# A change to a kernel

A Trainium2 kernel in Tile. Each change is traced through the code before it is run; then its result is given, and at the end why.

## The reference

~~~python
import numpy as np
import jax
import jax.numpy as jnp
def _softmax(x, axis=-1):
    return jax.nn.softmax(x, axis=axis)
def _gelu(x):
    return jax.nn.gelu(x, approximate=True)
def _silu(x):
    return jax.nn.silu(x)
def _sigmoid(x):
    return jax.nn.sigmoid(x)
def _layernorm(x, axis=-1, eps=1e-5):
    m = jnp.mean(x, axis=axis, keepdims=True)
    v = jnp.var(x, axis=axis, keepdims=True)
    return (x - m) / jnp.sqrt(v + eps)
def _scatter_add(tgt, idx, src, axis=0):
    return tgt.at[idx].add(src)
def _segment_sum(src, seg, n):
    return jax.ops.segment_sum(src, seg, n)
kernel_name = 'mk_adj_resnorm_d1_adj_256_13a3ee'
def setup_inputs(seed: int = 0):
    np.random.seed(seed)
    _w = jnp.asarray
    def _rec_inputs():
        import jax
        import jax.numpy as jnp
        _gk = jax.random.key(seed)
        x = 7.22e-05 + 1 * jax.random.normal(jax.random.fold_in(_gk, 1), (8, 4096, 256), jnp.float32)
        _w = (1.0 + jnp.arange(4096, dtype=jnp.float32)) ** -0.5
        _w = _w / _w.mean()
        _pij = jnp.clip(0.00195312 * _w[:, None] * _w[None, :], 0.0, 1.0)
        _a = jax.random.uniform(jax.random.fold_in(_gk, 2), (4096, 4096)) < _pij
        _a = jnp.logical_or(_a, jnp.swapaxes(_a, -1, -2))
        _a = jnp.logical_or(_a, jnp.eye(4096, dtype=bool))
        _af = _a.astype(jnp.float32)
        _af = _af * jax.random.uniform(jax.random.fold_in(_gk, 3), (4096, 4096), jnp.float32, 0.05, 0.119748)
        adj = _af
        return x, adj
    x, adj = _rec_inputs()
    def _L0_gnn_setup():
        import jax, jax.numpy as jnp
        import numpy as np
        B, N, F_IN, F_OUT = (8, 4096, 256, 256)
        key = jax.random.key(seed)
        k1, k2, k3 = jax.random.split(key, 3)
        H = jax.random.normal(k1, (B, N, F_IN), dtype=jnp.float32)
        W = jax.random.normal(k2, (F_IN, F_OUT), dtype=jnp.float32) * (1.0 / np.sqrt(F_IN))
        A = jax.random.normal(k3, (N, N), dtype=jnp.float32) * (1.414 * np.sqrt(2.0 / (N + N)))
        return {'H': H, 'W': W, 'A': A}
    _L0_gnn_all = _L0_gnn_setup()
    _L0_gnn_in = {k: v for k, v in _L0_gnn_all.items() if k in ('W', )}
    del _L0_gnn_all
    return {
        "x": x,
        "adj": adj,
        "L0_gnn_W": _L0_gnn_in["W"],
    }
def reference(x, adj, L0_gnn_W):
    import jax
    import jax.numpy as jnp
    def _L0_gnn_ref(H, W, A):
        import jax, jax.numpy as jnp
        import numpy as np
        B, N, F_IN, F_OUT = (8, 4096, 256, 256)
        HW = jnp.einsum('bnf,fo->bno', H, W)
        A_norm = jax.nn.relu((A + A.T) * 0.5)
        D = jnp.sum(A_norm, axis=1)
        D_safe = jnp.where(D > 0, D, 1.0)
        d_inv_sqrt = jnp.where(D > 0, D_safe ** (-0.5), 0.0)
        DAD = d_inv_sqrt[:, None] * A_norm * d_inv_sqrt[None, :]
        L_norm = jnp.eye(N, dtype=H.dtype) - DAD
        out = jnp.einsum('nm,bmo->bno', L_norm, HW)
        return jax.nn.relu(out)
    x = _layernorm(x + _L0_gnn_ref(x, L0_gnn_W, adj), axis=-1)
    return x
~~~

## The kernel

This version passes the check below. Parts that the changes do not touch are left out, as marked.

~~~python
from contextlib import ExitStack, nullcontext
from itertools import chain, groupby
import concourse.bass as bass
import concourse.tile as tile
from concourse import mybir
from concourse.masks import make_identity
from concourse._compat import with_exitstack
F32 = mybir.dt.float32
AF = mybir.ActivationFunctionType
ALU = mybir.AluOpType
AX = mybir.AxisListType
BF16 = mybir.dt.bfloat16
I32 = mybir.dt.int32
U32 = mybir.dt.uint32
U8 = mybir.dt.uint8
KINDS = [15, 1, 4, 2, 8, 16, 64, 32, 128, 240, 51, 204, 60, 195, 0]
SEQ = [*range(1, 10), 0, *range(10, 16)]
HUBS = [2] * 16
CAPS = [
    [3, 4, 3, 3, 3, 2, 3, 3, 2, 3, 3, 3, 3, 3, 11],
    [3, 3, 3, 3, 3, 3, 3, 2, 2, 2, 2, 2, 3, 3, 6],
    [3, 3, 3, 3, 2, 2, 2, 2, 3, 3, 2, 2, 2, 2, 4],
# ... lines 23 to 36 left out
FIRST = [
# ... lines 38 to 62 left out
):
    nc = tc.nc
    B, N, F = x.shape
    FO = w.shape[1]
    P = 128
    S = 512
    A = S // P
    NS = N // S
    NB = N // P
    FC = F // P
    G = B * FO
    NU = NB // 2
    Q = 64
    E = 32
    QU = P // E
    NE = 2 * QU
    HOLD = 10
    RING = 12
    REACH = 5
    LONG = 28
    EPS = 1e-5
    NK = len(KINDS)
    L = 64
    mid = KINDS.index(16), KINDS.index(51)
    NL = NK - 1
    def blocks(u):
        return min(2, NB - 1 - 2 * u)
    def upto_tile(u, ks):
        return max((FIRST[u][k] + CAPS[u][k] + 1) // 2 for k in ks)
    tiles = [upto_tile(u, range(NK)) for u in range(NU)]
    def owners(u, t):
        kinds_at = [k for k in range(NK) for s in (2 * t, 2 * t + 1) if FIRST[u][k] <= s < FIRST[u][k] + CAPS[u][k]]
        masks = [KINDS[k] or 255 for k in kinds_at]
        if all(m & (m - 1) == 0 for m in masks):
            return ALONE
        both = blocks(u) == 2
        return max(2 if both and m & 15 and m >> QU else int(m & 15 == 0) for m in masks)
    ALONE = 3
# ... lines 101 to 103 left out
    const = ctx.enter_context(tc.tile_pool(name="const", bufs=1))
    dram = ctx.enter_context(tc.tile_pool(name="dram", bufs=1, space=bass.MemoryType.DRAM))
    ident = const.tile([P, P], F32, name="ident")
    make_identity(nc, ident)
    w_sb = const.tile([P, FC, FO], F32, name="w_sb")
    nc.scalar.dma_start(w_sb, w.rearrange("(c p) o -> p c o", p=P))
    uses = const.tile([P, NB, N // E], U8, name="uses")
    part = const.tile([P, NB, NS], F32, name="part")
    neg_half = const.tile([P, NB], F32, name="neg_half")
    nc.vector.memset(neg_half, -0.5)
    e = const.tile([P, NB], F32, name="e")
    r = const.tile([P, NB], F32, name="r")
    minus_r = const.tile([P, NB], F32, name="minus_r")
    a_dram = dram.tile([N + 1, N], F32, name="a_dram")
    g_dram = dram.tile([N + 1, G], F32, name="g_dram")
    zero = const.tile([NB, P], F32, name="zero")
# ... lines 120 to 122 left out
    psum = ctx.enter_context(tc.tile_pool(name="psum", bufs=4, space=bass.MemoryType.PSUM))
    ipool = ctx.enter_context(tc.tile_pool(name="ipool", bufs=2))
    lists = {}
    lower = const.tile([P, P], BF16, name="lower")
    ones = const.tile([P, P], BF16, name="ones")
# ... lines 128 to 131 left out
    iota_q = const.tile([P, P], F32, name="iota_q")
# ... lines 133 to 135 left out
    iota_p = const.tile([P, 1], F32, name="iota_p")
# ... lines 137 to 139 left out
    jval = const.tile([P, NB], F32, name="jval")
# ... lines 141 to 143 left out
    carry = const.tile([P, NL, NB], BF16, name="carry")
    nc.vector.memset(carry, 1.0)
    nc.vector.memset(carry[:, :, 0:1], 0.0)
    kinds = const.tile([P, NL], F32, name="kinds")
    limit = const.tile([P, NU, NL], F32, name="limit")
    base = const.tile([P, NU, NL], F32, name="base")
# ... lines 150 to 153 left out
    group_of = const.tile([P, NU, max(map(len, alone))], BF16, name="group_of")
    nc.vector.memset(group_of, 0.0)
    flags = []
    def constants(u):
        with tc.issue_after(flags[-1]):
            set_constants(u)
    def set_constants(u):
        for k in range(NL):
            nc.gpsimd.memset(limit[:, u, k : k + 1], float(CAPS[u][k] * L))
            nc.gpsimd.memset(base[:, u, k : k + 1], float(FIRST[u][k] * L + 1))
        for n, t in enumerate(alone[u]):
            for i in range(2):
                for k in range(1, 1 + NE):
                    if FIRST[u][k] <= 2 * t + i < FIRST[u][k] + CAPS[u][k]:
                        g = QU * (2 * u + 1) + KINDS[k].bit_length() - 1
                        nc.gpsimd.memset(group_of[i * L : (i + 1) * L, u, n : n + 1], float(g))
    own = const.tile([P, NE, 2], F32, name="own")
# ... lines 171 to 174 left out
    chained = const.tile([P, NE], F32, name="chained")
    nc.vector.memset(chained, 1.0)
    nc.vector.memset(chained.rearrange("p (b k) -> p b k", b=2)[:, :, 0:1], 0.0)
    over = const.tile([P, NU], F32, name="over")
    plan = {}
    def scan(tot, low, n, name):
        incl = ipool.tile([P, n], F32, tag=f"incl{n}", name=f"incl_{name}", bufs=1)
        nc.vector.tensor_tensor_scan(
            incl, carry.rearrange("p k m -> p (k m)")[:, :n], tot, 0.0, ALU.mult, ALU.add
        )
        pos = ipool.tile([P, n], F32, tag=f"pos{n}", name=f"pos_{name}", bufs=1)
        nc.vector.tensor_sub(pos, incl, tot)
        nc.vector.tensor_add(pos, pos, low)
        return pos, incl
    def patterns(u):
        def t(shape, name, dtype=F32, **kw):
            return ipool.tile(shape, dtype, tag=name, name=f"{name}_{u}", **kw)
        def weave(out, pairs_of, by):
            nc.vector.scalar_tensor_tensor(out, pairs_of[:, :, 1], by, pairs_of[:, :, 0], ALU.mult, ALU.add)
# ... lines 194 to 207 left out
        two = t([P, QU, NB], "two", bufs=1)
# ... lines 209 to 212 left out
        nc.vector.scalar_tensor_tensor(pat, four[:, 1], 16.0, four[:, 0], ALU.mult, ALU.add)
        nc.vector.tensor_scalar(two, two, 1.0, None, ALU.min)
        ones_q = t([P, 2, NB], "ones_q", bufs=1)
        weave(ones_q, two.rearrange("p (b h) m -> p b h m", h=2), 4.0)
        quarter = t([P, NB], "quarter", bufs=1)
        nc.vector.scalar_tensor_tensor(quarter, ones_q[:, 1], 16.0, ones_q[:, 0], ALU.mult, ALU.add)
        nc.vector.tensor_scalar(four, four, 1.0, None, ALU.min)
        block = t([P, NB], "block", bufs=1)
        nc.vector.scalar_tensor_tensor(block, four[:, 1], 2.0, four[:, 0], ALU.mult, ALU.add)
# ... lines 222 to 232 left out
    def count(u, tot, low):
        kind = plan[u][1].rearrange("p k m -> p (k m)")
        nc.tensor.matmul(tot, lhsT=ones, rhs=kind, start=True, stop=True)
        nc.tensor.matmul(low, lhsT=lower, rhs=kind, start=True, stop=True)
    def place(u, tot, low):
        pat, kind = plan[u]
# ... lines 239 to 241 left out
        total = ipool.tile([P, NL], F32, tag="total", name=f"total_{u}", bufs=1)
        nc.vector.tensor_copy(total, incl.rearrange("p (k m) -> p k m", k=NL)[:, :, NB - 1])
        free = ipool.tile([P, NL], F32, tag="free", name=f"free_{u}", bufs=1)
        nc.vector.tensor_tensor(free, total, limit[:, u], ALU.min)
        nc.vector.tensor_add(free, free, base[:, u])
        ends = ipool.tile([P, NL], F32, tag="ends", name=f"ends_{u}", bufs=1)
        nc.vector.tensor_add(ends, base[:, u], limit[:, u])
        upper = ipool.tile([P, NL], F32, tag="upper", name=f"upper_{u}", bufs=1)
        nc.vector.tensor_copy(upper, limit[:, u])
        nc.vector.tensor_tensor(total, total, limit[:, u], ALU.max)
        upto = ipool.tile([P, 3, NE], F32, tag="upto", name=f"upto_{u}", bufs=1)
        nc.vector.tensor_copy(upto[:, 0], limit[:, u, singles])
        off = ipool.tile([P, 3, NE], F32, tag="off", name=f"off_{u}", bufs=1)
        nc.vector.tensor_copy(off[:, 0], base[:, u, singles])
        wants = ipool.tile([P, NE], F32, tag="wants", name=f"wants_{u}", bufs=1)
        reach = ipool.tile([P, NE], F32, tag="reach", name=f"reach_{u}", bufs=1)
        def offer(s, chain, to):
            def by(a):
                return a.rearrange("p (b r i) -> p " + chain, b=2, r=2)
            def each(a):
                a = a.rearrange("p (b i) -> p b i", b=2) if chain == "b i r" else a
                return a.unsqueeze(len(a.shape))
            has, shift, then = upto[:, s], off[:, s + 1], upto[:, s + 1]
            left, end, all_ = each(free[:, to]), each(ends[:, to]), by(reach)
            n = all_.shape[-1]
            first = (slice(None),) * (len(all_.shape) - 1)
            if n == 2:
                nc.vector.tensor_sub(reach, total[:, singles], has)
# ... lines 270 to 287 left out
        fits = ipool.tile([P, NL, NB], F32, tag=f"incl{NL * NB}", name=f"fits_{u}", bufs=1)
# ... lines 289 to 291 left out
        step = ipool.tile([P, 2, NE], F32, tag="step", name=f"step_{u}", bufs=1)
        nc.vector.tensor_sub(step, off[:, 1:], off[:, :2])
        for s in range(2):
            more = ipool.tile([P, NE, NB], F32, tag="used" if s else "way", name=f"more_{u}_{s}", bufs=1)
# ... lines 296 to 310 left out
        slot = ipool.tile([P, NB], F32, tag="slot", name=f"slot_{u}", bufs=4)
        nc.vector.tensor_reduce(slot, pos.rearrange("p k m -> p m k"), AX.X, ALU.add)
        none = ipool.tile([P, NB], F32, tag="none", name=f"none_{u}", bufs=1)
        nc.vector.tensor_scalar(none, slot, 0.0, None, ALU.is_equal)
        rest = ipool.tile([P, NB], BF16, tag="rest", name=f"rest_{u}", bufs=4)
        nc.vector.scalar_tensor_tensor(rest, pat, 0.0, none, ALU.is_gt, ALU.mult)
        plan[u] = slot, rest
    def count_rest(u, tot, low):
        rest = plan[u][1]
        nc.tensor.matmul(tot, lhsT=ones, rhs=rest, start=True, stop=True)
        nc.tensor.matmul(low, lhsT=lower, rhs=rest, start=True, stop=True)
    def place_rest(u, tot, low):
        slot, rest = plan[u]
        pos, incl = scan(tot, low, NB, f"r{u}")
        yield
        room = CAPS[u][KINDS.index(0)] * L
        nc.vector.tensor_scalar(over[:, u : u + 1], incl[:, NB - 1 : NB], float(room), None, ALU.is_gt)
        fits = ipool.tile([P, NB], F32, tag="fits1", name=f"fits1_{u}", bufs=1)
        nc.vector.scalar_tensor_tensor(fits, pos, float(room), rest, ALU.is_lt, ALU.mult)
# ... lines 330 to 333 left out
        ip = ipool.tile([P, NB], I32, tag="ip", name=f"ip_{u}", bufs=1)
        nc.vector.tensor_scalar(ip, slot, -1.0, None, ALU.add)
        digit = ipool.tile([P, NB], I32, tag="digit", name=f"digit_{u}", bufs=1)
        at = ipool.tile([P, 2, NB], F32, tag="at", name=f"at_{u}", bufs=4)
# ... lines 338 to 342 left out
    def spread(u, hot, inn, val):
        at, t = plan[u], tiles[u]
# ... lines 345 to 362 left out
        )
        nc.vector.tensor_scalar(val[:, :, 1, :t], inn[:, :, :t], iota_p, None, ALU.mult)
    def collect(u, pl):
        hot, val = plan[u]
        for m in range(NB):
            nc.tensor.matmul(
                pl,
                lhsT=hot[:, m, :],
                rhs=val[:, m, :, : tiles[u]],
                start=(m == 0),
                stop=(m == NB - 1),
            )
    def index(u, pl):
        t = tiles[u]
        low = ipool.tile([P, tmax], F32, tag="low", name=f"low_{u}")
        nc.vector.tensor_scalar(low[:, :t], pl[:, 1, :], float(N), None, ALU.add)
        nc.vector.scalar_tensor_tensor(low[:, :t], pl[:, 0, :], float(P), low[:, :t], ALU.mult, ALU.add)
        gi = ipool.tile([P, tmax], U32, tag="gi", name=f"gi_{u}", bufs=3)
        nc.vector.tensor_copy(gi[:, :t], low[:, :t])
        ai = ipool.tile([P, tmax], U32, tag="ai", name=f"ai_{u}", bufs=3)
        n = 0
        for who, run_of in groupby(range(t), lambda k: owner[u][k]):
            run_of = list(run_of)
            ts = slice(run_of[0], run_of[-1] + 1)
            if who == ALONE:
                k = group_of[:, u, n : n + len(run_of)]
                nc.vector.scalar_tensor_tensor(ai[:, ts], low[:, ts], float(N // E), k, ALU.mult, ALU.add)
                n += len(run_of)
            else:
                rows, k = (NU, u) if who == 2 else (NB, 2 * u + 1 + who)
# ... lines 393 to 395 left out
    def run(steps):
        for _ in steps:
            pass
    blocks_pool = ctx.enter_context(tc.tile_pool(name="adj", bufs=4))
    with (
        tc.tile_pool(name="sym", bufs=3) as spool,
        tc.tile_pool(name="xin", bufs=2) as xpool,
        tc.tile_pool(name="stat1", bufs=2) as stat1,
        ExitStack() as holds,
    ):
        hpool = {
            m: holds.enter_context(tc.tile_pool(name=f"hold_{m}", bufs=1)) for m in range(NB - HOLD, NB)
        }
        strips = holds.enter_context(tc.tile_pool(name="strips", bufs=10))
        def load_adj(i, j):
            t = blocks_pool.tile([P, A, S], F32, tag="adj", name=f"adj_{i}_{j}")
            nc.sync.dma_start(
                t,
                adj[i * S : (i + 1) * S, j * S : (j + 1) * S].rearrange("(a p) s -> p a s", p=P),
            )
            return t
        def symmetrise(i, j, tij, tji, sym):
            for a in range(A):
                pt = psum.tile([P, S], F32, tag="b0", name=f"tr_{i}_{j}_{a}")
                for c in range(A):
                    ins = nc.tensor.transpose(
                        pt[:, c * P : (c + 1) * P], tji[:, c, a * P : (a + 1) * P], ident
                    )
                done_pe.append(ins.ins)
                nc.vector.tensor_add(sym[:, a, :], pt, tij[:, a, :])
                yield
        def keep(i, j, sym, diag):
            nc.scalar.activation(sym, sym, AF.Relu, scale=0.5)
            rows = slice(i * A, (i + 1) * A)
            sums = stat1.tile([P, A, S // E], F32, tag="sums", name=f"sums_{i}_{j}", bufs=3)
            nc.vector.tensor_reduce(sums, sym.rearrange("p a (c q) -> p a c q", q=E), AX.X, ALU.add)
            ins = nc.gpsimd.tensor_scalar(
                uses[:, rows, j * S // E : (j + 1) * S // E], sums, 0.0, None, ALU.is_gt
            )
            flags.append(ins.ins)
            nc.vector.tensor_reduce(part[:, rows, j], sums, AX.X, ALU.add)
            nc.scalar.dma_start(
# ... lines 438 to 442 left out
        def degrees(i):
            ms = slice(i * A, (i + 1) * A)
            deg = stat1.tile([P, A], F32, tag="deg", name=f"deg_{i}")
            none = stat1.tile([P, A], F32, tag="none", name=f"none_{i}")
            nc.vector.tensor_reduce(deg, part[:, ms, :], AX.X, ALU.add)
            nc.vector.tensor_scalar(none, deg, 0.0, None, ALU.is_le)
            nc.vector.tensor_add(e[:, ms], deg, none)
            nc.gpsimd.tensor_tensor(r[:, ms], e[:, ms], neg_half[:, :A], ALU.pow)
            nc.vector.tensor_scalar(minus_r[:, ms], r[:, ms], -1.0, None, ALU.mult)
        def lower_diagonal(i, diag):
            ms = slice(i * A, (i + 1) * A)
            minus_e = stat1.tile([P, A], F32, tag="minus_e", name=f"minus_e_{i}")
            nc.vector.tensor_scalar(minus_e, e[:, ms], -1.0, None, ALU.mult)
            for a in range(A):
                m = i * A + a
                nc.vector.scalar_tensor_tensor(
                    diag[:, a, :], ident, minus_e[:, a : a + 1], diag[:, a, :], ALU.mult, ALU.add
                )
                nc.gpsimd.dma_start(
                    a_dram[m * P : (m + 1) * P, m * P : (m + 1) * P], diag[:, a, :]
                )
        held = {}
        lead = [psum.tile([P, S], F32, tag="b1", name=f"lead_{c}") for c in range(G // S)]
# ... lines 466 to 469 left out
        def load(t, source):
            with tc.issue_after(loads[-1]) if loads else nullcontext():
                loads.append(nc.gpsimd.dma_start(t, source).ins)
        def fetch(m):
            t = strips.tile([P, P], F32, tag="strip", name=f"strip_{m}")
            load(t, a_dram[m * P : (m + 1) * P, :P])
            return t
        def multiply(m, g, strip):
            for c in range(G // S):
                nc.tensor.matmul(
                    lead[c],
                    lhsT=strip,
                    rhs=g[:, c * S : (c + 1) * S],
                    start=not done,
                    stop=len(done) == NB - 1,
                    skip_group_check=True,
                )
                yield
            done.append(m)
        def form(m, known, alone=False):
            H = B // 2
            xin = []
            for h in range(2):
                t = xpool.tile([P, H, F], F32, tag="xin", name=f"xin_{m}_{h}", bufs=3)
# ... lines 494 to 496 left out
                else:
                    nc.sync.dma_start(t, source)
                xin.append(t)
            xt = xpool.tile([P, B, FC, P], F32, tag="xt", name=f"xt_{m}", bufs=1)
            for b in range(0, B, 2):
                pt = psum.tile([P, 2, FC, P], F32, tag="b0", name=f"xtr_{m}_{b}")
                for k in range(2):
                    for c in range(FC):
                        nc.tensor.transpose(pt[:, k, c, :], xin[b // H][:, b % H + k, c * P : (c + 1) * P], ident)
                nc.scalar.copy(xt[:, b : b + 2], pt)
                yield
            if known:
                g = xpool.tile([P, G], F32, tag="g", name=f"gt_{m}")
            else:
                g = hpool[m].tile([P, G], F32, name=f"held_{m}")
            for b in range(0, B, 2):
                pg = psum.tile([P, 2 * FO], F32, tag="b0", name=f"pg_{m}_{b}")
                for k in range(2):
                    for c in range(FC):
                        ins = nc.tensor.matmul(
                            pg[:, k * FO : (k + 1) * FO],
                            lhsT=xt[:, b + k, c, :],
# ... lines 519 to 521 left out
                        )
                done_pe.append(ins.ins)
                to = g[:, b * FO : (b + 2) * FO]
                if known:
# ... lines 526 to 529 left out
            if known:
                nc.scalar.dma_start(g_dram[m * P : (m + 1) * P, :], g)
                waiting.append((m, g, fetch(m)))
            else:
                held[m] = g
        def release(m):
            g = held.pop(m)
            if m % 2:
                nc.vector.tensor_scalar(g, g, r[:, m : m + 1], None, ALU.mult)
            else:
                nc.scalar.mul(g, g, r[:, m : m + 1])
            nc.scalar.dma_start(g_dram[m * P : (m + 1) * P, :], g)
            waiting.append((m, g, fetch(m)))
        diags = {}
        def release_all(i):
            for m in range(i * A, (i + 1) * A):
                if m in held:
                    release(m)
            lower_diagonal(i, diags.pop(i))
        known, early = [], list(range(NB - HOLD, NB))
        def quota(i, j):
            if i in (2, 3) and j == i:
                return 0
            return int(j > i or i > 3)
        due = [[n + 1, constants, (u,)] for n, u in enumerate(SEQ)]
        def run_due(flush=False):
            for d in due:
                d[0] -= 1
            while due and (flush or due[0][0] <= 0):
                _, fn, args = due.pop(0)
                fn(*args)
        begun_lists = {}
        def more(u):
            next(begun_lists[u], None)
        def count_place(u):
            tot = psum.tile([P, NL * NB], F32, tag="b0", name=f"tot_{u}")
            low = psum.tile([P, NL * NB], F32, tag="b0", name=f"low_{u}")
            count(u, tot, low)
            begun_lists[u] = place(u, tot, low)
            more(u)
        def count_place_rest(u):
            pr = psum.tile([P, 2, NB], F32, tag="b0", name=f"pr_{u}")
            count_rest(u, pr[:, 0], pr[:, 1])
            run(place_rest(u, pr[:, 0], pr[:, 1]))
        def collect_index(u):
            pl = psum.tile([P, 2, tiles[u]], F32, tag="b0", name=f"pl_{u}")
            collect(u, pl)
            run(index(u, pl))
        def spread_early(u):
            hot = spool.tile([P, A, S], F32, tag="sym", name=f"hot_{u}")
            mixed = blocks_pool.tile([P, A, S], F32, tag="adj", name=f"mixed_{u}")
            mixed = mixed.rearrange("p a s -> p (a s)")
            n = NB * tmax
            return spread(
                u,
                hot.rearrange("p a s -> p (a s)").bitcast(BF16).rearrange("p (m q) -> p m q", q=P),
                mixed[:, : n // 2].bitcast(BF16).rearrange("p (m t) -> p m t", t=tmax),
                mixed[:, n : 2 * n].bitcast(BF16).rearrange("p (m k t) -> p m k t", k=2, t=tmax),
            )
        for _ in form(early.pop(0), False):
            pass
        for i in range(NS):
            diag = stat1.tile([P, A, P], F32, tag="diag", name=f"diag_{i}")
            for j in range(i, NS):
# ... lines 594 to 596 left out
                parts = [(p, spool.tile([P, A, S], F32, tag="sym", name=f"sym_{p[0]}_{p[1]}")) for p in parts]
                beside = [multiply(*args) for args in waiting]
                waiting.clear()
                products = len(beside)
                for _ in range(quota(i, j)):
                    if known:
                        beside.append(form(known.pop(0), True, i >= 4))
                    elif early:
                        beside.append(form(early.pop(0), False))
                for p, sym in parts:
                    for _ in symmetrise(*p, sym):
# ... lines 608 to 623 left out
            if i in (1, 2, 3, 4):
# ... lines 625 to 629 left out
                if i < 4:
                    due.append([at + 2 + 3 * gap, count_place_rest, (u,)])
            if i in (2, 4):
                u = SEQ[i // 2 - 1]
                at = 4 if i == 2 else 0
                pieces = spread_early(u)
                due += [[at + k, next, (pieces, None)] for k in (1, 2, 3, 3, 4)]
                due.append([at + 5, collect_index, (u,)])
            due.sort(key=lambda d: d[0])
        run_due(True)
# ... lines 640 to 645 left out
    def residual(i, engine):
        xr = blocks_pool.tile([P, B, F], F32, tag="adj", name=f"xr_{i}")
        engine.dma_start(xr, x[:, i * P : (i + 1) * P, :].rearrange("b p f -> p b f"))
        return xr
    def evict(i, py, ypool):
        y = ypool.tile([P, B, FO], F32, tag="y", name=f"y_{i}", bufs=1)
        for c in range(G // S):
            nc.scalar.activation(
                y.rearrange("p b o -> p (b o)")[:, c * S : (c + 1) * S],
                py[c],
                AF.Relu,
                scale=minus_r[:, i : i + 1],
            )
        return y
    def moments(i, y, z, stat):
        nc.vector.tensor_add(z, z, y)
        return statistics(i, z, stat)
    def statistics(i, z, stat, tag=""):
        n = z.shape[1]
        stats = stat.tile([P, n, 6], F32, tag=f"stats{n}", name=f"stats_{i}{tag}")
        mv = stat.tile([P, n, 2], F32, tag=f"mv{n}", name=f"mv_{i}{tag}")
        rstd = stat.tile([P, n], F32, tag=f"rstd{n}", name=f"rstd_{i}{tag}")
        for b in range(n):
            nc.vector.bn_stats(stats[:, b, :], z[:, b, :])
        for b in range(n):
            nc.vector.bn_aggr(mv[:, b, :], stats[:, b, :])
        nc.vector.tensor_scalar(rstd, mv[:, :, 1], EPS, None, ALU.add)
        return mv, rstd
    def inverse_root(i, v, stat):
        n = v.shape[1]
        half = stat.tile([P, n], F32, tag="half", name=f"half_{i}")
        bits = stat.tile([P, n], I32, tag="bits", name=f"bits_{i}")
        root = stat.tile([P, n], F32, tag="root", name=f"root_{i}")
# ... lines 679 to 686 left out
    def normalise(i, z, mv, rstd):
        for b in range(B):
            nc.vector.tensor_scalar(
                z[:, b, :],
                z[:, b, :],
                mv[:, b, 0:1],
                rstd[:, b : b + 1],
                ALU.subtract,
                ALU.mult,
            )
    def store(i, z):
        nc.sync.dma_start(out[:, i * P : (i + 1) * P, :].rearrange("b p f -> p b f"), z)
# ... lines 699 to 701 left out
    def steps_of(u):
# ... lines 703 to 709 left out
        for t in range(tiles[u]):
            pair = kind_at.get(2 * t), kind_at.get(2 * t + 1)
            if pair[0] == pair[1] and pair[0] in whole:
                whole[pair[0]].append(t)
                continue
            todo.append(
                [
                    (t, i, b, j)
                    for b in range(2)
                    for i, kind in enumerate(pair)
                    for j in range(QU)
                    if kind is not None and (kind or every) >> QU * b + j & 1
                ]
            )
        rounds = []
        while any(todo):
            todo = [ops for ops in todo if ops]
            taken = {}
            for ops in todo[: REACH if blocks(u) == 2 else RING]:
                for op in ops:
                    taken.setdefault((op[1], op[3]), op)
            rounds.append(list(taken.values()))
            todo = [[op for op in ops if op not in rounds[-1]] for ops in todo]
        n = len(rounds)
        first_b1 = min([r for r in range(n) if any(op[2] for op in rounds[r])], default=n)
        last_b0 = max([r for r in range(n) if any(not op[2] for op in rounds[r])], default=-1)
        def full(t, b):
            return [(t, None, b, None)]
        def weave(*several):
            several = [list(s) for s in several]
            total = [len(s) for s in several]
            out = []
            while any(several):
                at = max(range(len(several)), key=lambda k: (len(several[k]) / max(total[k], 1), total[k]))
                out.append(several[at].pop(0))
            return out
        held = range(HUBS[u])
        out = [full(-1, 0)] if HUBS[u] else []
        starts = [full(t, 0) for t in whole[15]]
        if not out and starts:
            out.append(starts.pop(0))
        if blocks(u) == 1:
            return out + [full(-1 - h, 0) for h in held[1:]] + starts + rounds + [full(t, 0) for t in whole[0]]
# ... lines 753 to 763 left out
    with (
        tc.tile_pool(name="ypool", bufs=2) as ypool,
        tc.tile_pool(name="rows", bufs=1) as apool,
        ExitStack() as gath,
    ):
        hubs = [
            gath.enter_context(tc.tile_pool(name=f"hub_{h}", bufs=1)).tile([P, G], F32, name=f"g_hub{h}")
            for h in range(max(HUBS))
        ]
        ring = [
            gath.enter_context(tc.tile_pool(name=f"gath_{k}", bufs=1)).tile([P, G], F32, name=f"g{k}")
            for k in range(RING)
        ]
        ring_rows = [apool.tile([P, 2 * P], F32, tag=f"a{k}", name=f"ga{k}") for k in range(RING)]
        hub_rows = [
            [apool.tile([P, P], F32, tag=f"h{h}{b}", name=f"gh{h}_{b}") for b in range(2)] for h in range(max(HUBS))
        ]
        lpool = gath.enter_context(tc.tile_pool(name="spread", bufs=1))
        stat = gath.enter_context(tc.tile_pool(name="stat", bufs=3))
# ... lines 783 to 789 left out
        engines = {
            "pe": mybir.EngineType.PE,
            "act": mybir.EngineType.Activation,
            "dve": mybir.EngineType.DVE,
            "pool": mybir.EngineType.Pool,
            "sp": mybir.EngineType.SP,
        }
        def queue(engine):
            traced = reversed(nc.cur_bb.bb.instructions)
            return tc.issue_after(next(i for i in traced if i.engine == engines[engine]))
        def load_hub_rows(units, h, b):
            u = next((v for v in units if HUBS[v] > h and blocks(v) > b), None)
            if u is None:
                return
            i = 2 * u + 1 + b
            with queue("pool"):
                nc.gpsimd.dma_start(
                    hub_rows[h][b], a_dram[h * P : (h + 1) * P, i * P : (i + 1) * P]
                )
            got[u, -1 - h, b] = (hub_rows[h][b], hubs[h], 0, False)
        def gather(n):
# ... lines 811 to 813 left out
            gi, ai = plan[u]
            with queue("pool"):
                nc.gpsimd.indirect_dma_start(
                    out=at if both else at[:, : E if one else P],
                    out_offset=None,
                    in_=a_pairs if both else a_groups if one else a_rows,
                    in_offset=bass.IndirectOffsetOnAxis(ap=ai[:, t : t + 1], axis=0),
                    element_offset=P if both else 0,
                )
            with queue("pool"):
                nc.gpsimd.indirect_dma_start(
                    out=gt,
                    out_offset=None,
                    in_=g_dram,
                    in_offset=bass.IndirectOffsetOnAxis(ap=gi[:, t : t + 1], axis=0),
                    bounds_check=N if n < RING else N - 1,
                    oob_is_err=False,
                )
            got[u, t] = (at, gt, P if both else 0, one)
        def gather_ahead():
            nonlocal asked, eaten
            while eaten < asked and not uses_left[order[eaten]]:
                eaten += 1
            while asked < len(order) and asked - eaten < RING:
                gather(asked)
                asked += 1
            if asked == len(order) and asked - eaten < RING and NB - 1 not in xr:
                xr[NB - 1] = ring[asked % RING].rearrange("p (b f) -> p b f", b=B)
                with queue("pool"):
                    nc.gpsimd.dma_start(
                        xr[NB - 1], x[:, (NB - 1) * P :, :].rearrange("b p f -> p b f")
                    )
                with queue("pool"):
                    nc.gpsimd.drain()
        later = []
        def after(n, fn, *args):
            later.append((n, fn, args))
        def run_later(by):
            ready = [l for l in later if l[0] <= by]
            later[:] = [(n - by, fn, args) for n, fn, args in later if n > by]
            for _, fn, args in ready:
                fn(*args)
        u = SEQ[0]
        xr = {i: residual(i, nc.sync) for i in (0, *range(2 * u + 1, 2 * u + 1 + blocks(u)))}
        for h in range(max(HUBS)):
            with queue("pool"):
                nc.gpsimd.dma_start(hubs[h], g_dram[h * P : (h + 1) * P, :])
            for b in range(2):
                load_hub_rows(SEQ, h, b)
        asked = eaten = 0
        py = {0: lead}
        gather_ahead()
        left = {}
        def finish_last(i):
            z, banks = xr.pop(i), py.pop(i)
            y = ypool.tile([P, B, FO], F32, tag="y", name=f"y_{i}", bufs=1)
            n = S // FO
            parts = [slice(c * n, (c + 1) * n) for c in range(G // S)]
            for c, bs in enumerate(parts):
                with queue("act"):
                    nc.scalar.activation(
                        y[:, bs].rearrange("p b o -> p (b o)"),
                        banks[c],
                        AF.Relu,
                        scale=minus_r[:, i : i + 1],
                    )
            with queue("pool"):
                nc.gpsimd.tensor_add(z[:, parts[0]], z[:, parts[0]], y[:, parts[0]])
            with queue("dve"):
                nc.vector.tensor_add(z[:, parts[1]], z[:, parts[1]], y[:, parts[1]])
            stats = []
            for c in range(len(parts) + 1):
                if c < len(parts):
                    if c == 2:
                        with queue("dve"):
                            nc.vector.tensor_add(z[:, parts[3]], z[:, parts[3]], y[:, parts[3]])
                    with queue("dve"):
                        mv, rstd = statistics(i, z[:, parts[c]], stat, f"_{c}")
                    if c == 0:
                        with queue("pool"):
                            nc.gpsimd.tensor_add(z[:, parts[2]], z[:, parts[2]], y[:, parts[2]])
                    with queue("pool"):
                        nc.gpsimd.tensor_tensor(rstd, rstd, neg_half[:, :n], ALU.pow)
                    stats.append((mv, rstd))
                if c == 0:
                    continue
                bs, (mv, rstd) = parts[c - 1], stats[c - 1]
                shift = stat.tile([P, n], F32, tag="shift", name=f"shift_{c - 1}")
                with queue("dve"):
                    nc.vector.scalar_tensor_tensor(shift, mv[:, :, 0], -1.0, rstd, ALU.mult, ALU.mult)
                for b in range(n):
                    nc.scalar.activation(
                        y[:, bs.start + b, :],
                        z[:, bs.start + b, :],
                        AF.Identity,
                        bias=shift[:, b : b + 1],
                        scale=rstd[:, b : b + 1],
                    )
                engine = nc.sync if c < len(parts) else nc.scalar
                engine.dma_start(out[bs, i * P : (i + 1) * P, :].rearrange("b p f -> p b f"), y[:, bs])
        def finish(i):
            if i == NB - 1:
                while later:
                    run_later(1)
                while finished:
                    exchange([])
                finish_last(i)
                return
            with queue("act"):
                y = evict(i, py.pop(i), ypool)
            def rest():
                z = xr.pop(i)
                with queue("dve"):
                    mv, var = moments(i, y, z, stat)
                with queue("dve"):
                    rstd = inverse_root(i, var, stat)
                in_turn(normalise, i, z, mv, rstd)
                finished.append((i, z))
            after(2, rest)
        def exchange(rows):
            if finished:
                with queue("sp"):
                    store(*finished.pop(0))
            load_rows(rows)
        def load_rows(rows):
            for i in rows:
                if i not in xr:
                    with queue("act"):
                        xr[i] = residual(i, nc.scalar)
        ahead = {u: {k: SEQ[n + k] for k in (1, 2, 3, 4, 5) if n + k < NU} for n, u in enumerate(SEQ)}
        def prepare(u):
            if 2 in ahead[u]:
                v = ahead[u][2]
                in_turn(
                    run,
                    spread(
                        v,
                        lpool.tile([P, NB, P], BF16, tag="hot", name=f"hot_{v}", bufs=1),
                        lpool.tile([P, NB, tmax], BF16, tag="inn", name=f"inn_{v}", bufs=1),
                        lpool.tile([P, NB, 2, tmax], BF16, tag="val", name=f"val_{v}", bufs=1),
                    ),
                )
            for k in (4, 5) if u == SEQ[0] else (5,):
                if k in ahead[u]:
                    in_turn(patterns, ahead[u][k])
        def lists(u):
            one = psum.tile([P, S], F32, tag="b0", name=f"lists0_{u}")
            two = psum.tile([P, S], F32, tag="b0", name=f"lists1_{u}")
            w = NL * NB
            tot, low = one[:, :w], two[:, :w]
            pr = one[:, w : w + 2 * NB].rearrange("p (k m) -> p k m", k=2)
            reads = []
            with queue("pe"):
                if 4 in ahead[u]:
                    count(ahead[u][4], tot, low)
                if 3 in ahead[u]:
                    count_rest(ahead[u][3], pr[:, 0], pr[:, 1])
                if 2 in ahead[u]:
                    v = ahead[u][2]
                    pl = two[:, w : w + 2 * tiles[v]].rearrange("p (k t) -> p k t", k=2)
                    collect(v, pl)
                    reads.append(index(v, pl))
            if 3 in ahead[u]:
                reads.append(place_rest(ahead[u][3], pr[:, 0], pr[:, 1]))
            if 4 in ahead[u]:
                reads.append(place(ahead[u][4], tot, low))
            def read(last):
                for steps in reads:
                    in_turn(next, steps, None)
                if last:
                    for steps in reads:
                        in_turn(run, steps)
            read(False)
            after(6, read, True)
        def in_turn(fn, *args):
            with queue("dve"):
                fn(*args)
        finished = []
        finish(0)
        ticks = []
        def follow(this, other):
            tc.add_manual_dep(
                this.ins,
                other.ins.name,
                mybir.DependencyInfo(mybir.DependencyClass.Sync, mybir.DependencyReason.DATA),
                reason="two row tiles of the array take turns at a bank",
            )
        def product(u, op, c, ps, cols, start, stop):
            t, _, b, _ = op
            at, gt, apart, one = got[u, t] if t >= 0 else got[u, t, b]
            off = -cols.start if one else b * apart
            with queue("pe"):
                return nc.tensor.matmul(
                    py[2 * u + 1 + b][c][cols, :],
                    lhsT=at[ps, off + cols.start : off + cols.stop],
                    rhs=gt[ps, c * S : (c + 1) * S],
                    start=start,
                    stop=stop,
                    skip_group_check=True,
                )
        NC = G // S
        def tiled(u, step, last):
            for m in range(NC):
                ins = None
                for i in range(2):
                    c = (m + 2 * i) % NC
                    for op in step:
                        if op[1] != i:
                            continue
                        before = ins
                        ins = product(
                            u,
                            op,
                            c,
                            slice(i * L, (i + 1) * L),
                            slice(op[3] * E, (op[3] + 1) * E),
                            False,
                            op in last and m >= NC // 2,
                        )
                        if before is None:
                            if len(ticks) > 1:
                                follow(ins, ticks[-2])
                with queue("act"):
                    ticks.append(nc.scalar.nop())
                follow(ticks[-1], ins)
        for q, (u, step) in enumerate(steps):
            new = q == 0 or steps[q - 1][0] != u
            if new:
                after(6, prepare, u)
                rows = [2 * u + 1 + b for b in range(2)] if q > 0 and blocks(u) == 2 else []
                if q == 0:
                    after(8, exchange, [])
                elif rows:
                    after(6, exchange, rows[:1])
                    after(10, exchange, rows[1:])
                else:
                    after(2, exchange, [])
                    after(4, exchange, [])
                if sum(v == u for v, _ in steps) >= LONG:
                    v = ahead[u][1]
                    after(LONG, load_rows, [2 * v + 1 + b for b in range(2)])
                left, begun = {}, set()
                for v, st in steps[q:]:
                    if v == u:
                        for _, _, b, j in st:
                            for e in range(QU) if j is None else [j]:
                                left[b, e] = left.get((b, e), 0) + 1
                for b in range(blocks(u)):
                    py[2 * u + 1 + b] = []
            touched = sorted({b for _, _, b, _ in step})
            for b in touched:
                if not py[2 * u + 1 + b]:
                    py[2 * u + 1 + b] = [
                        psum.tile([P, S], F32, tag=f"b{b}", name=f"py_{u}_{b}_{c}") for c in range(NC)
                    ]
            if step[0][1] is None:
                (op,) = step
                b = op[2]
                hs = {(b, e) for e in range(QU)}
                assert not hs & begun or hs <= begun
                for h in hs:
                    left[h] -= 1
                for c in range(NC):
                    product(
                        u, op, c, slice(0, P), slice(0, P), not hs & begun, not any(left[h] for h in hs)
                    )
                begun |= hs
            else:
                for op in step:
                    assert op[2:] in begun
                    left[op[2:]] -= 1
                last = [op for op in step if not left[op[2:]]]
                tiled(u, step, last)
            for op in step:
                t = op[0]
                uses_left[u, t] -= 1
                if t < 0:
                    load_hub_rows(SEQ[SEQ.index(u) + 1 :], -1 - t, op[2])
            gather_ahead()
            run_later(2)
            for b in touched:
                if not any(left[b, e] for e in range(QU)):
                    if b == 0:
                        after(2, lists, u)
                    finish(2 * u + 1 + b)
        while later:
            run_later(1)
        while finished:
            exchange([])
    anyf = ipool.tile([P, 1], F32, tag="anyf", name="anyf")
    nc.vector.tensor_reduce(anyf, over, AX.X, ALU.max)
    anyi = ipool.tile([P, 1], I32, tag="anyi", name="anyi")
    nc.vector.tensor_copy(anyi, anyf)
    short = nc.values_load(anyi[0:1, 0:1], min_val=0, max_val=1)
    with tc.If(short > 0):
        with (
            tc.tile_pool(name="full", bufs=3) as full,
            tc.tile_pool(name="ypool3", bufs=2) as ypool,
            tc.tile_pool(name="stat3", bufs=3) as stat,
        ):
            for i in range(NB):
                lt = full.tile([P, NB, P], F32, tag="l", name=f"l_{i}", bufs=2)
                nc.sync.dma_start(
                    lt, a_dram[:N, i * P : (i + 1) * P].rearrange("(m p) q -> p m q", p=P)
                )
                py = [psum.tile([P, S], F32, tag="b0", name=f"pz_{i}_{c}") for c in range(G // S)]
                for m in range(NB):
                    gt = full.tile([P, G], F32, tag="g", name=f"gf_{i}_{m}", bufs=4)
                    nc.sync.dma_start(gt, g_dram[m * P : (m + 1) * P, :])
                    for c in range(G // S):
                        nc.tensor.matmul(
                            py[c],
                            lhsT=lt[:, m, :],
                            rhs=gt[:, c * S : (c + 1) * S],
                            start=(m == 0),
                            stop=(m == NB - 1),
                        )
                y = evict(i, py, ypool)
                z = residual(i, nc.scalar)
                mv, var = moments(i, y, z, stat)
                normalise(i, z, mv, inverse_root(i, var, stat))
                store(i, z)
_INS = ["x", "adj", "L0_gnn_W"]
_OUTS = [((8, 4096, 256), "float32")]
def kernel(**inputs):
    import numpy as _np
    import concourse.bacc as _bacc
    import concourse.tile as _tile
    from concourse import mybir as _mybir
    from concourse.bass_utils import run_bass_kernel_spmd as _run
    nc = _bacc.Bacc("TRN2", target_bir_lowering=False, num_devices=1)
    arrays, args = {}, []
    for name in _INS:
        a = _np.ascontiguousarray(inputs[name])
        arrays[f"in_{name}_dram"] = a
        args.append(nc.dram_tensor(f"in_{name}_dram", a.shape, _mybir.dt.from_np(a.dtype), kind="ExternalInput").ap())
    for i, (shape, dtype) in enumerate(_OUTS):
        dt = _mybir.dt.from_np(_np.dtype(dtype))
        args.append(nc.dram_tensor(f"out_{i}_dram", shape, dt, kind="ExternalOutput").ap())
    with _tile.TileContext(nc) as tc:
        kernel_body(tc, *args)
    r = _run(nc, [arrays], core_ids=[0])
    got = tuple(r.results[0][f"out_{i}_dram"] for i in range(len(_OUTS)))
    return got[0]
~~~

## The check

Each version is built for the chip and then run in the instruction-level simulator with its race detector on. The run must end, and the outputs must be finite and agree with the reference within bounds. A version can fail by a data race, a semaphore race, a deadlock, NaN or inf, wrong values, a read of memory that it has not written, or a refusal by the build. The simulator fills memory that was never written with NaN and refuses most reads of bytes that still belong to an earlier tile. Tile gives a tile its slot at its first write; tiles of one tag take their slots in the order in which the code first writes them, while other ready work may be reordered; a deadlock over slots is found when the kernel is built.

## Change 1, to the kernel above

~~~diff
--- before.py
+++ after.py
@@ -1033,9 +1033,7 @@
                         if before is None:
                             if len(ticks) > 1:
                                 follow(ins, ticks[-2])
-                with queue("act"):
-                    ticks.append(nc.scalar.nop())
-                follow(ticks[-1], ins)
+                ticks.append(ins)
         for q, (u, step) in enumerate(steps):
             new = q == 0 or steps[q - 1][0] != u
             if new:
~~~

### Trace

1. The diff has one hunk, in `tiled`. It removes the ScalarE `nc.scalar.nop()` traced under `queue("act")` and the edge `follow(ticks[-1], ins)`, and appends the matmul `ins` itself to `ticks`. It touches the list `ticks`, the Sync edge `follow(ins, ticks[-2])`, the ScalarE queue and the PSUM tiles `py[2 * u + 1 + b][c]` (tags `b0`, `b1`). No tile, shape or pool changes.

2. The geometry: `G = 2048`, `S = 512`, so `NC = 4`. Each `py` tile is [128, 512] fp32, 2 KiB per partition, one bank. The operands are sliced `slice(i * L, (i + 1) * L)` with `L = 64`, so i=0 is the row tile at partitions 0-63 and i=1 the one at 64-127. The output is `[cols, :]` with `E = 32`, one quadrant `op[3]`.

3. The loop by hand, `c = (m + 2 * i) % NC`:
- m=0: i=0 writes c=0, i=1 writes c=2.
- m=1: c=1, then c=3.
- m=2: c=2, then c=0.
- m=3: c=3, then c=1.
- m=0 of the next step: c=0, then c=2.

Within one m the two row tiles use different banks. Two trips apart, each bank changes row tile. With `taken.setdefault((op[1], op[3]), op)` a round can hold both (0, j) and (1, j). Where they share `b`, m=0 i=1 and m=2 i=0 write the same bank and quadrant from different row tiles. The Trainium skill (PSUM) states that such writes collide and that software must synchronise them.

4. The waits before the change. The nop of trip k waited on the last matmul of trip k. The first matmul of trip k+2 waited on that nop, since `ticks[-2]` at trip k+2 is entry k. The first two trips have `len(ticks)` of 0 and 1 and take no edge. The chain was matmul, nop, matmul, with two Sync edges across engines.

5. The waits after the change. `ticks` still grows by one entry per m, so `ticks[-2]` is still trip k, now its last matmul. `follow` takes `other.ins.name`, and `product` returns the result of `nc.tensor.matmul`, on which `.ins` is already used as `this.ins`. The operand has the right form. Can `ins` be `None` when appended? `rounds.append(list(taken.values()))` runs only while `any(todo)`, so a round built there holds an op with `op[1]` in {0, 1}. The last lines of `steps_of` are left out. An empty step would already fail at `step[0][1]`.

6. Does the edge from trip k+2 to trip k still order the bank? The edge keeps `DependencyClass.Sync`, but both ends are now on TensorE. Two cases follow.
- The edge is lowered to a semaphore wait. The increment then sits on the matmul itself, which the Trainium skill (PSUM) gives as the sound completion signal. The Trainium skill (TensorE) states that matmuls complete in program order, so the last of trip k covers the earlier ones. Later matmuls of trip k+2 start behind its first. Bank c=2 from m=0 i=1 is complete before m=2 i=0 starts, and bank c=0 is complete before m=2 i=1.
- The edge is reduced to queue order. Data edges between two TensorE instructions get queue order only, and that does not suffice across row tiles. Then m=2 i=0 can start on bank c=2 while m=0 i=1 is in flight, with only the matmuls of m=1 between them.

How a manual Sync edge within one engine is lowered is not shown in the printed code. The printed line names the class `Sync` explicitly, as distinct from the `NoSync` class used for ordering alone, so the printed code asks for the first case.

7. Can the edge close a cycle? It points from a later matmul to one traced two trips earlier. `queue("pe")` chains TensorE instructions in trace order, in the same direction. The awaited matmul needs nothing from the waiting one, so the wait is met once it drains.

8. The removed nop had neighbours. `queue("act")` takes the last traced ScalarE instruction, so `evict` and the `residual` loads in `load_rows` were queued behind a nop, and so behind recent matmuls. They now queue behind an earlier ScalarE instruction. `evict` reads `py[c]`, and its order after the matmuls comes from that tile's tracked writes. `residual` writes a fresh `adj` tile whose slot waits for a release. The trace order of first writes per tag is unchanged, and ScalarE loses waits and gains none, so no slot cycle is added.

9. Across steps, trip m=2 i=0 (c=2) is followed by the next tiled step's m=0 i=1 (c=2). That trip's first matmul follows `ticks[-2]`, the old m=2 entry, which closes it. The `start` and `stop` flags and the order of accumulation are untouched, so the values stay as they were.

10. No fault is certain on every schedule. The riskiest access is the m=2, i=0 matmul into bank c=2 after the m=0, i=1 matmul. It is closed by `follow(ins, ticks[-2])` with class `Sync`. The remaining risk is the second case of step 6, which would show as a PSUM bank conflict, and the cross-engine detour of the old code gives that risk real weight. On the printed lines the version is expected to pass.

Verdict before the run: it passes the check (chance of passing: 57 in 100).

### Result

The version failed with a data race.

~~~text
PsumBankConflict: PSUM bank conflict (core 0): PE WRITE(py_1_0_2_5877) and the earlier PE WRITE(py_1_0_2_5877) both use PSUM bank 4, partitions 0-31, and nothing orders them: the earlier instruction is PE instruction #2340 and engine PE is only synchronized with PE instructions through #2300. PSUM collision: two Tensor Engine matmuls from different row tiles (stationary operands at SBUF partitions 64 and 0, tiling mode 64x32) write the same PSUM bank quadrant (partitions 0-31 and 0-31) without ordering. The PE array runs different row tiles of one tiling mode concurrently; on trn2 this is NRT error 1004 (PSUM_COLLISION) at 4 or more fp32 columns per matmul and silently wrong sums at 1-2 columns.
Prior Instruction I-5931 :  PE Matmult out=[dt.float32@py_1_0_2_5877_set:[[512, 32], [1, 512]]] in=[dt.float32@g0_5719_set+132096:[[2048, 64], [1, 512]], dt.float32@ga0_5764_set+16384:[[256, 64], [1, 32]]] start_tensor_calc=False stop_tensor_calc=False tile_size=(64, 32) tile_position=(64, 0) 
Current Instruction I-5942 :  PE Matmult out=[dt.float32@py_1_0_2_5877_set:[[512, 32], [1, 512]]] in=[dt.float32@g0_5719_set+1024:[[2048, 64], [1, 512]], dt.float32@ga0_5764_set:[[256, 64], [1, 32]]] start_tensor_calc=False stop_tensor_calc=False tile_size=(64, 32) tile_position=(0, 0) 
~~~

## Trying a fix

The second case of step 6: Tile reduced `follow(ins, ticks[-2])` to queue order. I-5931 is the m=0, i=1 write at position (64, 0), I-5942 the m=2, i=0 write at (0, 0), both in `py_1_0_2`, and PE knows of PE only through #2300. A repair must route completion through another engine; SP spares ScalarE.

~~~diff
--- before.py
+++ after.py
@@ -1034,5 +1034,7 @@
                             if len(ticks) > 1:
                                 follow(ins, ticks[-2])
-                ticks.append(ins)
+                with queue("sp"):
+                    ticks.append(nc.sync.nop())
+                follow(ticks[-1], ins)
         for q, (u, step) in enumerate(steps):
             new = q == 0 or steps[q - 1][0] != u
~~~

Each trip's SP nop waits for its last matmul, and the first matmul two trips later waits for that nop, so both edges cross engines and the bank changes row tile only after completion. ScalarE stays free of nops. The new risk is a cycle on the SP queue, which also carries the stores from `exchange`. Those wait only for work traced earlier, and their slots are released in trace order, so a deadlock looks unlikely. Chance of passing: 86 in 100.

The patched version passed the check.

The run confirms that two cross-engine edges close the conflict in the simulator; the patched version was not run on a chip. It cures the fault: from the third trip on, each trip's first matmul waits, through an SP nop, for the last matmul of the trip two earlier. The "must" above is too strong: another engine is one way to get the order, and row tiles that each write a bank of their own would not need it. It gives up the direct matmul edge of the change: a relay nop is back, now on SP, where the stores of `exchange` queue behind it. ScalarE stays free of nops.

## Why change 1 failed

The rule is in the message and in the Trainium skill (PSUM), which agree: different row tiles of one tiling mode writing one bank quadrant need software synchronisation, and queue order does not give it. Before the change, `follow(ticks[-1], ins)` and `follow(ins, ticks[-2])` protected these lines, each edge crossing engines by way of the ScalarE nop.

The hazard is the chip's own, status 1004 at these 512 columns; whether this pair overlaps there, with the m=1 matmuls between them, was not run.

The trace in hindsight. Step 3 found the exact pair and step 6 set out the failing case, then chose against it: "The printed line names the class `Sync` explicitly ... so the printed code asks for the first case." That assumed the class name yields a semaphore wait between two matmuls. The same step had already stated that data edges between two TensorE instructions get queue order only and that this fails across row tiles; the new edge joins two matmuls.

Step 10 noted the detour and still called the access closed. Its "No fault is certain on every schedule" is false too, since the pair lies on one queue in program order and the built program holds no wait that orders its two matmuls.

Step 9's "which closes it" is false for the same reason, though its index is right. Its "so the values stay as they were" does not follow either: the flags and the program order are unchanged, but with the two writes unordered the values are not assured on a chip. Step 7's "the wait is met once it drains" speaks of a wait the message shows absent. The patched version passed, so no second fault lay behind this one for the check.

To carry over. When a change removes a nop that relays an ordering between matmuls of different row tiles sharing a PSUM bank quadrant, check which engine each end of the remaining edge sits on. A manual `Sync` edge from matmul to matmul gave no wait here and does not count as closing the bank.
